# A change to a kernel

A Trainium2 kernel in raw Bass. Each change is traced through the code before it is run; then its result is given, and at the end why.

## The inputs

The reference program's inputs, by name, type and shape:

~~~text
x: float32 [8, 128, 144]
cond_1152: float32 [8, 144]
L0_cond_P: float32 [144, 64]
L0_cond_W: float32 [2016, 144]
L0_cond_b: float32 [2016]
L1_cond_W_qkv: float32 [144, 432]
L1_cond_b_qkv: float32 [432]
L1_cond_W_proj: float32 [144, 144]
L1_cond_b_proj: float32 [144]
L1_cond_W_fc1: float32 [144, 576]
L1_cond_b_fc1: float32 [576]
L1_cond_W_fc2: float32 [576, 144]
L1_cond_b_fc2: float32 [144]
L1_cond_W_ada: float32 [144, 864]
L1_cond_b_ada: float32 [864]
L2_cond_ln1_w: float32 [144]
L2_cond_ln1_b: float32 [144]
L2_cond_wq: float32 [144, 144]
L2_cond_wk: float32 [144, 144]
L2_cond_wv: float32 [144, 144]
L2_cond_wo: float32 [144, 144]
L2_cond_wo_b: float32 [144]
L2_cond_ln2_w: float32 [144]
L2_cond_ln2_b: float32 [144]
L2_cond_fc1_w: float32 [144, 576]
L2_cond_fc1_b: float32 [576]
L2_cond_fc2_w: float32 [576, 144]
L2_cond_fc2_b: float32 [144]
L2_cond_ada_w: float32 [144, 864]
L2_cond_ada_b: float32 [864]
L3_cond_g1: float32 [1]
L3_cond_g2: float32 [1]
L3_cond_qkv_w: float32 [432, 144]
L3_cond_qkv_b: float32 [432]
L3_cond_qg: float32 [1]
L3_cond_kg: float32 [1]
L3_cond_proj_w: float32 [144, 144]
L3_cond_proj_b: float32 [144]
L3_cond_fc1_w: float32 [576, 144]
L3_cond_fc1_b: float32 [576]
L3_cond_fc2_w: float32 [144, 576]
L3_cond_fc2_b: float32 [144]
L3_cond_ada_w: float32 [864, 144]
L3_cond_ada_b: float32 [864]
~~~

## The kernel

This version passes the check below. Parts that the changes do not touch are left out, as marked.

~~~python
from contextlib import ExitStack
import numpy as np
import concourse.bass as bass
from concourse import mybir
F32 = mybir.dt.float32
BF16 = mybir.dt.bfloat16
U32 = mybir.dt.uint32
I32 = mybir.dt.int32
ALU = mybir.AluOpType
ACT = mybir.ActivationFunctionType
AX_X = mybir.AxisListType.X
B, T, C = 8, 128, 144
D = 64
CT = C - 128
KT = CT + 1
# ... lines 16 to 21 stand in the diff
Q1, Q2, Q3 = slice(1, 6, 2), slice(0, 3, 2), slice(4, 5)
# ... lines 23 to 29 stand in the diff
LN_EPS = [1e-6, 1e-5, 0.0]
RSQRT_SEED = 1597463007.0
# ... lines 32 to 36 left out
VISITS = LAYERS * B
# ... lines 38 to 52 left out
def program(nc, t, out, spread_mods):
    ctx = ExitStack()
    with ctx:
        def sb(name, shape, dt=F32):
            return ctx.enter_context(nc.sbuf_tensor(name, shape, dt))
        def sem(name):
            return ctx.enter_context(nc.semaphore(name))
        x = sb("x", [T, B, C])
        x_t, x_u = sb("x_t", [128, B * T]), sb("x_u", [CT, B * T])
        c_t, c_u = sb("c_t", [128, B]), sb("c_u", [KT, B])
        e_t, e_u = sb("e_t", [128, B]), sb("e_u", [KT, B])
        s_t, s_u = sb("s_t", [128, B]), sb("s_u", [KT, B])
        p_t, p_u, pT = sb("p_t", [128, D]), sb("p_u", [CT, D]), sb("pT", [D, C])
        skw_t, skw_r = sb("skw_t", [128, D * D]), sb("skw_r", [128, D * D])
# ... lines 67 to 76 stand in the diff
        adaw_u = [sb(f"adaw_u{l}", [KT, 6 * C]) for l in range(LAYERS)]
        aff_t = sb("aff_t", [128, 6])
        aff_u = sb("aff_u", [B, 2, 3, CT])
        qkg = sb("qkg", [T, 2])
        ident = sb("ident", [128, 128])
# ... lines 82 to 87 left out
        half, nhalf = sb("half", [32, 1]), sb("nhalf", [T, 2])
# ... lines 89 to 112 left out
        brief = sb("brief", [128, 6, B * D])
# ... lines 114 to 116 left out
        ef = [brief[0:D, 4:6, :].rearrange("p f (b d) -> p f b d", b=B), sb("ef1", [D, 2, B, D])[:]]
        mod_t = sb("mod_t", [128, LAYERS, 4, B])
        mod_w = sb("mod_w", [128, B])
# ... lines 120 to 126 stand in the diff
        vare, rstd = sb("vare", [T, 2, 2]), sb("rstd", [T, 2, 2])
        msq = sb("msq", [T, 2, 2])
# ... lines 129 to 131 left out
        mT_t, mT_u = sb("mT_t", [128, 2, T]), sb("mT_u", [KS, 2, T], BF16)
        tail = [[sb(f"tail{k}{h}", [T, CT]) for h in range(2)] for k in range(2)]
        tailp = [[sb(f"tailp{k}{h}", [T, SLOTS, KT], BF16) for h in range(2)] for k in range(2)]
        qk = [sb(f"qk{h}", [T, 2, H, HD]) for h in range(2)]
        sq = sb("sq", [T, 2 * H, HD])
        ssq, hy, ny, my = sb("ssq", [T, 2, H]), sb("hy", [T, 2, H]), sb("ny", [T, 2, H]), sb("my", [T, 2, H])
        res = [sb(f"res{h}", [T, 2, H, HD]) for h in range(2)]
# ... lines 139 to 145 left out
        v_aug = [tile.rearrange("p (h r) -> p h r", h=H)
                 for tile in (brief[:, 4, :], brief[:, 5, :], sb("v_aug2", [T, H * 32])[:])]
        nmax = sb("nmax", [T, 2, H])
# ... lines 149 to 157 stand in the diff
        ps = ctx.enter_context(nc.psum_tensor("ps", [128, 8, 512], F32))
        ld = {n: sem("ld_" + n) for n in ("cond", "p", "skw", "x", "misc", "ada0", "ada1", "ada2",
# ... lines 160 to 162 left out
        pool_step = sem("pool_step")
        dve_step = sem("dve_step")
        early_consts = sem("early_consts")
# ... lines 166 to 177 left out
        tail_cast, tail_left, tailw_ready = sem("tail_cast"), sem("tail_left"), sem("tailw_ready")
        act_step = sem("act_step")
        tailp_ready, tail2p_ready = sem("tailp_ready"), sem("tail2p_ready")
        table_used = sem("table_used")
        var1, rstd1 = sem("var1"), sem("rstd1")
        var2, rstd2 = sem("var2"), sem("rstd2")
        ln_ready, ln2_ready = sem("ln_ready"), sem("ln2_ready")
        hT_full, hT_ready = sem("hT_full"), sem("hT_ready")
# ... lines 186 to 191 stand in the diff
        s_full, max_ready = sem("s_full"), sem("max_ready")
        nmp_ready, mT_full, nmT_ready = sem("nmp_ready"), sem("mT_full"), sem("nmT_ready")
        sT_full, prob_ready, prob_used = sem("sT_full"), sem("prob_ready"), sem("prob_used")
        o_raw_ready, back_full, o_n_ready = sem("o_raw_ready"), sem("back_full"), sem("o_n_ready")
        oT_full, oT_ready = sem("oT_full"), sem("oT_ready")
        proj_full, att_ready, att_added = sem("proj_full"), sem("att_ready"), sem("att_added")
        fc1_full, hid_ready = sem("fc1_full"), sem("hid_ready")
        fc2_full, mlp_ready, mlp_added = sem("fc2_full"), sem("mlp_ready"), sem("mlp_added")
# ... lines 200 to 210 left out
        def _(sp):
            def load(dst, src, s):
                sp.dma_start(dst, src).then_inc(ld[s], 16)
# ... lines 214 to 231 left out
            load(aff_u[:], t["aff_u"], "misc")
            load(qkg[:], t["qkg"], "misc")
# ... lines 234 to 240 stand in the diff
            sp.wait_ge(gmod_ready, LAYERS)
            sp.dma_start(spread_mods, gmod_b[:]).then_inc(gmod_stored, 16)
            sp.wait_ge(gmod_stored, 16)
            for l in range(LAYERS):
                if l == 1:
# ... lines 246 to 252 stand in the diff
        def mlp_step(slot, lag):
            m = (slot - lag) // 2
            return m if slot >= lag and (slot - lag) % 2 == 0 and m < STEPS else None
# ... lines 256 to 258 left out
        def _(pool):
            g = nc.gpsimd
            n = [0]
            def step(ins):
                n[0] += 1
                ins.then_inc(pool_step, 1)
                pool.wait_ge(pool_step, n[0])
# ... lines 266 to 315 left out
            for h in range(2):
                for k in range(2):
# ... lines 318 to 324 stand in the diff
                for k in range(2):
                    mul, add = mod_t[:, l, 2 * k + 1, :], mod_t[:, l, 2 * k, :]
# ... lines 327 to 339 left out
            def tail_parts(kind, v, input_ready, used, done):
# ... lines 341 to 352 left out
                step(g.tensor_tensor(y[:], y[:], m[:, 0:CT], ALU.add))
                step(g.tensor_copy(p[:, Q1, 0:CT], again(Q1)))
# ... lines 355 to 378 stand in the diff
            loaded(act, "cond")
            a.activation(e_t[:], c_t[:], ACT.Exp, scale=-1.0)
            a.activation(e_u[0:CT, :], c_u[0:CT, :], ACT.Exp, scale=-1.0).then_inc(silu_e, 1)
# ... lines 382 to 429 left out
            for l in range(LAYERS):
                act.wait_ge(tail_left, LAYERS + l + 1)
                a.activation(tailw[:, l, :], tails[:, l, :], ACT.Copy).then_inc(tailw_ready, 1)
            act.wait_ge(gram_read, 2)
            a.activation(sel[:], one_h[:].rearrange("p (h o) -> p h o", o=1).broadcast_to([128, H, 128]),
# ... lines 435 to 450 stand in the diff
                    act.wait_ge(qk_normed, 2 * (v - 2 * B) + k + 1)
                src = qk[h][:, k, :, :] if l == 2 else \
                    ps[:, 1, k * C:(k + 1) * C].rearrange("p (h d) -> p h d", d=HD)
                src = src.rearrange("p h (o d) -> p h o d", o=1).broadcast_to([T, H, 3, HD])
                dst = parts[k][h][:, :, 0:HROWS].rearrange("p h (s d) -> p h s d", d=HD)[:, :, (Q1, K1)[k], :]
                a.activation(dst, src, ACT.Copy).then_inc(first_parts, 1)
            def k_out(v):
                act.wait_ge(kT_full, v + 1)
                if v >= 2:
                    act.wait_ge(sT_full, 4 * (v - 2) + 4)
                for n in (0, 4):
                    a.activation(qkT[1][v % 2][:, n:n + 4, :].rearrange("p k t -> p (k t)"),
                                 ps[:, 7, :].bitcast(BF16)[:, n * T:(n + 4) * T], ACT.Copy).then_inc(kT_ready, 1)
            def exps(v, g):
                act.wait_ge(sT_full, 4 * v + g + 1)
                if v >= 1:
                    act.wait_ge(prob_used, 4 * (v - 1) + g + 1)
                a.activation(prob[g].rearrange("p i t -> p (i t)"), ps[:, 2 + g % 2, :], ACT.Exp,
                             scale=SCALE).then_inc(prob_ready, 1)
# ... lines 470 to 476 left out
            def bring_table(f):
                if tables[0]:
                    act.wait_ge(table_used, tables[0])
                tables[0] += 1
                a.activation(table_out[:], half[:], f).then_inc(table_used, 1)
            def gelu(m, r):
                f = ACT.Gelu if m // (B // 2) == 1 else ACT.Gelu_apprx_tanh
                if m >= 1:
                    act.wait_ge(fc2_full, m)
                act.wait_ge(fc1_full, 3 * m + r + 1)
                rows, n = (128, 2) if r < 2 else (64, 1)
# ... lines 488 to 539 stand in the diff
                return pe.matmul(o, lhsT, rhs, start=start, stop=stop, skip_group_check=True)
# ... lines 541 to 653 left out
            def refill(bk, s_, count):
                pe.wait_ge(*reader[bk])
                reader[bk] = (s_, count)
# ... lines 657 to 663 stand in the diff
                o = refill(0, hT_ready, v + 1)
                pe.wait_ge(ln_ready, v + 1)
                pe.transpose(o[:, 0:T], ln[0][v % 2][:, 0:128], ident[:])
                pe.wait_ge(tailp_ready, v + 1)
                turn_parts(o.bitcast(BF16)[0:KS, 2 * T:3 * T], tailp[0][v % 2]).then_inc(hT_full, 1)
            def h2_turn(m):
                o = refill(0, h2T_ready, 2 * m + 2)
                for h in range(2):
                    pe.wait_ge(ln2_ready, 2 * m + h + 1)
                    pe.transpose(o[:, h * T:(h + 1) * T], ln[1][h][:, 0:128], ident[:])
                for h in range(2):
                    pe.wait_ge(tail2p_ready, 2 * m + h + 1)
                    i = turn_parts(o.bitcast(BF16)[0:KS, (4 + h) * T:(5 + h) * T], tailp[1][h])
                i.then_inc(h2T_full, 1)
            def qkv(v):
# ... lines 679 to 684 stand in the diff
                mm(o[:, 0:3 * C], hT_t[h][:], qkvw_t[l][:], True, False)
                mm(o[:, 0:3 * C], hT_u[h][:], tailw[:, l, 0:3 * C], False, True).then_inc(qkv_full, 1)
            def fc1(m, r):
                l = m // (B // 2)
                o = refill(FC1_BANKS[r], hid_ready, 3 * m + r + 1)
# ... lines 690 to 699 stand in the diff
                if h == 0:
                    refill(5, mlp_ready, m + 1)
                    pe.wait_ge(hid_ready, 3 * m + 3)
                for c in range(FFC):
                    rows = 128 if c < 4 else 65
                    i = mm(ps[:, 5, h * C:(h + 1) * C], hid[0:rows, c, h, :], fc2w[l][0:rows, c, :], c == 0, c == FFC - 1)
                if h == 1:
# ... lines 707 to 713 stand in the diff
                i.then_inc((qT_full, kT_full)[k], 1)
# ... lines 715 to 721 left out
            def scores(v, g):
# ... lines 723 to 731 left out
            def max_turn(v):
                o = refill(7, nmT_ready, v + 1).bitcast(BF16)
                pe.wait_ge(nmp_ready, v + 1)
                pe.transpose(o[:, 0:T], nmp[v % 2][:], identb[:]).then_inc(mT_full, 1)
# ... lines 736 to 747 left out
            def pv(v, g):
                if g == 0:
                    refill(4, o_raw_ready, v + 1)
                    pe.wait_ge(v_ready, v + 1)
                pe.wait_ge(prob_ready, 4 * v + g + 1)
                for n in range(4):
                    i = mm(ps[32 * n:32 * n + 32, 4, g * T:(g + 1) * T], v_aug[v % 3][:, head_of(g, n), :], prob[g][:, n, :])
                i.then_inc(prob_used, 1)
            def o_back(v):
                o = refill(4, o_n_ready, v + 1)
                pe.wait_ge(o_raw_ready, v + 1)
                for g in range(4):
                    i = pe.transpose(o[:, g * T:(g + 1) * T], o_raw[v % 2][:, g, :], ident[:])
                i.then_inc(back_full, 1)
            def o_turn(v):
                o = refill(4, oT_ready, v + 1)
                pe.wait_ge(o_n_ready, v + 1)
                turn(o, o_n[v % 2]).then_inc(oT_full, 1)
            def proj(v):
# ... lines 767 to 774 stand in the diff
            qkv(0)
            h_turn(1)
            for slot in range(VISITS + 4):
# ... lines 778 to 823 stand in the diff
            n = [0]
            def did(ins):
                n[0] += 1
                ins.then_inc(dve_step, 1)
                return n[0]
            def need(count):
                dve.wait_ge(dve_step, count)
# ... lines 831 to 836 left out
            k = did(d.reciprocal(e_u[0:CT, :], e_u[0:CT, :]))
            need(k)
# ... lines 839 to 845 stand in the diff
            dve.wait_ge(early_consts, 2)
            d.tensor_copy(elim[:, :, 0:D], ps[0:32, 7, 0:2 * D].rearrange("p (q d) -> p q d", q=2)).then_inc(gram_read, 1)
# ... lines 848 to 991 left out
            def h_out(v):
                dve.wait_ge(hT_full, v + 1)
                if v >= 2:
                    dve.wait_ge(qkv_full, v - 1)
                modulated(v, 0)
                d.tensor_copy(hT_u[v % 2][:], ps[:, 0, :].bitcast(BF16)[0:KS, 2 * T:3 * T]).then_inc(hT_ready, 1)
            def h2_out(m):
                dve.wait_ge(h2T_full, m + 1)
                if m >= 1:
                    dve.wait_ge(fc1_full, 3 * m)
                d.tensor_copy(mT_u[:].rearrange("p h t -> p (h t)"),
                              ps[:, 0, :].bitcast(BF16)[0:KS, 4 * T:6 * T]).then_inc(h2T_ready, 1)
                modulated(2 * m, 1)
                modulated(2 * m + 1, 1).then_inc(h2T_ready, 1)
# ... lines 1006 to 1077 stand in the diff
                    dve.wait_ge(sT_full, 4 * (v - 2) + 4)
                for n in (0, 4):
                    d.tensor_copy(qkT[0][v % 2][:, n:n + 4, :].rearrange("p k t -> p (k t)"),
                                  ps[:, 6, :].bitcast(BF16)[:, n * T:(n + 4) * T]).then_inc(qT_ready, 1)
            def maxima(v, g):
                dve.wait_ge(s_full, 4 * v + g + 1)
                first = head_of(g, 0)
                d.tensor_reduce(nmax[:, v % 2, first:first + 7:2], ps[:, 6 + g % 2, :].rearrange("p (i t) -> p i t", i=4),
                                AX_X, ALU.max, negate=True).then_inc(max_ready, 1)
# ... lines 1087 to 1095 left out
            def max_out(v):
                dve.wait_ge(mT_full, v + 1)
                if v >= 2:
                    dve.wait_ge(sT_full, 4 * (v - 2) + 4)
                d.tensor_copy(nmT[v % 2][:], ps[:, 7, :].bitcast(BF16)[:, 0:T]).then_inc(nmT_ready, 1)
# ... lines 1101 to 1111 left out
            def gated(v):
                h, l, b = v % 2, v // B, v % B
                dve.wait_ge(proj_full, v + 1)
                if b == 0:
                    loaded(dve, f"gmod{l}")
                if v >= 2:
                    dve.wait_ge(att_added, v - 1)
                d.tensor_tensor(attd[h], ps[:, 4, 0:C], gmod[:, l, b, 0:C], ALU.mult).then_inc(att_ready, 1)
            def mlp_out(m):
# ... lines 1121 to 1135 stand in the diff
                if v >= 2:
                    dve.wait_ge(hT_full, v - 1)
                normalise(0, v, ln_ready)
# ... lines 1139 to 1149 left out
            dve.wait_ge(mods_ready, 1)
            dve.wait_ge(pre_read, pre_reads[-1])
# ... lines 1152 to 1205 stand in the diff
    f = {k: np.asarray(v) for k, v in inputs.items()}
    def rows(w, b=None):
        return np.concatenate([w, np.zeros((1, w.shape[1]), np.float32) if b is None else b[None, :]], axis=0)
# ... lines 1209 to 1213 left out
    order = np.concatenate([np.arange(HD) + HD * head_of(g, i) for g in range(4) for i in range(4)])
    p = f["L0_cond_P"]
# ... lines 1216 to 1221 stand in the diff
        return np.concatenate([p_.reshape(C + 1, -1) for p_ in parts], axis=1)
    qkv = [rows(f["L1_cond_W_qkv"], f["L1_cond_b_qkv"]),
           rows(np.concatenate([f["L2_cond_wq"], f["L2_cond_wk"], f["L2_cond_wv"]], axis=1)),
           rows(f["L3_cond_qkv_w"].T, f["L3_cond_qkv_b"])]
    fc1 = [rows(f["L1_cond_W_fc1"], f["L1_cond_b_fc1"]), rows(f["L2_cond_fc1_w"], f["L2_cond_fc1_b"]),
           rows(f["L3_cond_fc1_w"].T, f["L3_cond_fc1_b"])]
    a = {
# ... lines 1229 to 1236 left out
        "tmask": np.repeat(np.array([[-1, 0], [-1, 0], [0, 0], [0, 0], [0, 0], [-1, -1]], np.float32), KT, axis=0),
        "qkg": np.stack([np.broadcast_to(f["L3_cond_qg"], (T,)), np.broadcast_to(f["L3_cond_kg"], (T,))], axis=1),
# ... lines 1239 to 1251 stand in the diff
    nc = bacc.Bacc("TRN2", target_bir_lowering=False, num_devices=1)
# ... lines 1253 to 1262 left out
~~~

## The check

Each version is built for the chip and then run in the instruction-level simulator with its race detector on. The run must end, and the outputs must be finite and agree with the reference within bounds. A version can fail by a data race, a semaphore race, a deadlock, NaN or inf, wrong values, a read of memory that it has not written, or a refusal by the build. The simulator fills memory that was never written with NaN and refuses most reads of bytes that still belong to an earlier tile.

## Change 1, to the kernel above

~~~diff
--- before.py
+++ after.py
@@ -16,6 +16,7 @@
 H, HD = 16, 9
 FF = 4 * C
 FFC = 5
+FFP = 128 * FFC
 LAYERS = 3
 SLOTS = 6
 HROWS = SLOTS * HD
@@ -23,7 +24,8 @@
 K1, K2, K3 = slice(2, 5), slice(0, 2), slice(5, 6)
 KS = SLOTS * KT
 GM = 2 * C + 4 * CT
-WSPLIT = (3 * C + FF) // 4
+NTAIL = 3 * C + FFP
+WSPLIT = NTAIL // 4
 SCALE = float(HD) ** -0.5
 SQUARINGS = 7
 STEPS = LAYERS * B // 2
@@ -67,10 +69,10 @@
         skw_u = skw_r[0:KT, :]
         qkvw_t = [sb(f"qkvw_t{l}", [128, 3 * C]) for l in range(LAYERS)]
         projw_t = [sb(f"projw_t{l}", [128, C]) for l in range(LAYERS)]
-        projw_u = [sb(f"projw_u{l}", [KT, C]) for l in range(LAYERS)]
-        fc1w_t = [sb(f"fc1w_t{l}", [128, FF]) for l in range(LAYERS)]
-        tails = sb("tails", [KS, LAYERS, 3 * C + FF])
-        tailw = sb("tailw", [KS, LAYERS, 3 * C + FF], BF16)
+        projw_u = [sb(f"projw_u{l}", [128, C]) for l in range(LAYERS)]
+        fc1w_t = [sb(f"fc1w_t{l}", [128, FFP]) for l in range(LAYERS)]
+        tails = sb("tails", [KS, LAYERS, NTAIL])
+        tailw = sb("tailw", [KS, LAYERS, NTAIL], BF16)
         tmask = sb("tmask", [KS, 2])
         fc2w = [sb(f"fc2w{l}", [128, FFC, C]) for l in range(LAYERS)]
         adaw_t = [sb(f"adaw_t{l}", [128, 6 * C]) for l in range(LAYERS)]
@@ -120,7 +122,7 @@
         gmod_b = sb("gmod_b", [B, LAYERS, GM])
         gmod = sb("gmod", [T, LAYERS, B, GM])
         mod_v = sb("mod_v", [B, 2, CT])
-        tprod = gmod[0:KS, 1:3, :, :].rearrange("p l b g -> p (l b g)")[:, 0:LAYERS * (3 * C + FF)].rearrange(
+        tprod = gmod[0:KS, 1:3, :, :].rearrange("p l b g -> p (l b g)")[:, 0:LAYERS * NTAIL].rearrange(
             "p (l n) -> p l n", l=LAYERS)
         st6 = sb("st6", [T, 2, 2, 6])
         st2 = sb("st2", [T, 2, 2, 2])
@@ -149,9 +151,8 @@
         nmp = [sb(f"nmp{h}", [T, 128], BF16) for h in range(2)]
         nmT = [sb(f"nmT{h}", [128, T], BF16) for h in range(2)]
         orec = [sb(f"orec{h}", [T, H]) for h in range(2)]
-        o_n = [sb(f"o_n{h}", [T, C + 1]) for h in range(2)]
-        oT_t = [sb(f"oT_t{h}", [128, T]) for h in range(2)]
-        oT_u = [sb(f"oT_u{h}", [KT, T]) for h in range(2)]
+        o_n = [x_t[:, 256 * h:256 * h + 256] for h in range(2)]
+        oT = [x_t[:, 512 + 256 * h:768 + 256 * h].rearrange("p (k t) -> p k t", k=2) for h in range(2)]
         n_far = 4 * n_qkT + n_hid
         attd = [skw_r[:, n_far + h * C:n_far + (h + 1) * C] for h in range(2)]
         mlpd = skw_r[:, n_far + 2 * C:n_far + 4 * C].rearrange("p (h c) -> p h c", h=2)
@@ -186,6 +187,7 @@
         h2T_full, h2T_ready = sem("h2T_full"), sem("h2T_ready")
         qkv_full, qkv_read = sem("qkv_full"), sem("qkv_read")
         v_ready, squared, qk_normed = sem("v_ready"), sem("squared"), sem("qk_normed")
+        ssq_ready, norm_ready = sem("ssq_ready"), sem("norm_ready")
         first_parts, parts_ready = sem("first_parts"), sem("parts_ready")
         qT_full, qT_ready = sem("qT_full"), sem("qT_ready")
         kT_full, kT_ready = sem("kT_full"), sem("kT_ready")
@@ -234,7 +236,7 @@
             for l in range(LAYERS):
                 load(qkvw_t[l][:], t[f"qkv{l}"][0:128, :], f"blk{l}")
                 load(projw_t[l][:], t[f"proj{l}"][0:128, :], f"blk{l}")
-                load(projw_u[l][:], t[f"proj{l}"][128:C + 1, :], f"blk{l}")
+                load(projw_u[l][:], t[f"proj{l}"][128:256, :], f"blk{l}")
                 load(fc1w_t[l][:], t[f"fc1{l}"][0:128, :], f"blk{l}")
                 load(fc2w[l][:, 0:4, :], t[f"fc2{l}"][0:512, :].rearrange("(c p) n -> p c n", p=128), f"blk{l}")
                 load(fc2w[l][0:65, 4, :], t[f"fc2{l}"][512:FF + 1, :], f"blk{l}")
@@ -246,7 +248,7 @@
                     sp.wait_ge(tail_left, 2 * LAYERS)
                 load(gmod[:, l, :, :], spread_mods[:, l, :].partition_broadcast(T), f"gmod{l}")
             for pair in range(B // 2):
-                sp.wait_ge(mlp_added, 2 * (STEPS - B // 2 + pair) + 2)
+                sp.wait_ge(mlp_added, STEPS - B // 2 + pair + 1)
                 sp.dma_start(out[:, 2 * pair:2 * pair + 2, :], x[:, 2 * pair:2 * pair + 2, :]).then_inc(stored, 16)
             sp.wait_ge(stored, 16 * (B // 2))
         FC1_BANKS = (5, 0, 5)
@@ -318,7 +320,10 @@
                     g.memset(parts[k][h][:, :, HROWS:64], 0.0)
             for h in range(3):
                 g.memset(v_aug[h][:, :, HD:HD + 1], 1.0)
-                i = g.memset(v_aug[h][:, :, HD + 1:32], 0.0)
+                g.memset(v_aug[h][:, :, HD + 1:32], 0.0)
+            for h in range(2):
+                g.memset(o_n[h][:, C:C + 1], 1.0)
+                i = g.memset(o_n[h][:, C + 1:256], 0.0)
             i.then_inc(slots_zeroed, 1)
             loaded(pool, "misc")
             for l in range(LAYERS):
@@ -355,24 +360,73 @@
                 step(g.tensor_tensor(y[:], y[:], p[:, 1, 0:CT], ALU.subtract))
                 step(g.tensor_copy(p[:, Q2, 0:CT], again(Q2)))
                 g.tensor_tensor(p[:, 4, 0:CT], y[:], p[:, 0, 0:CT], ALU.subtract).then_inc(done, 1)
-            for slot in range(-2, VISITS + 3):
-                m = mlp_step(slot, 3)
-                v, u = slot + 2, slot - 2
-                if 0 <= u < VISITS:
-                    pool.wait_ge(att_ready, u + 1)
-                    g.tensor_tensor(x[:, u % B, :], x[:, u % B, :], attd[u % 2], ALU.add).then_inc(att_added, 1)
-                if v < VISITS:
-                    pool.wait_ge(var1, v + 1)
-                    h = v % 2
-                    g.tensor_tensor(rstd[:, 0, h:h + 1], vare[:, 0, h:h + 1], nhalf[:, 0:1], ALU.pow).then_inc(rstd1, 1)
-                if m is not None:
-                    pool.wait_ge(var2, m + 1)
-                    g.tensor_tensor(rstd[:, 1, :], vare[:, 1, :], nhalf[:], ALU.pow).then_inc(rstd2, 1)
-                if v < VISITS:
-                    tail_parts(0, v, (ln_ready, v + 1), (hT_full, v - 1) if v >= 2 else None, tailp_ready)
-                if m is not None:
-                    for n_ in (2 * m, 2 * m + 1):
-                        tail_parts(1, n_, (ln2_ready, n_ + 1), (h2T_full, m) if m >= 1 else None, tail2p_ready)
+            def attention_add(u):
+                pool.wait_ge(att_ready, u + 1)
+                g.tensor_tensor(x[:, u % B, :], x[:, u % B, :], attd[u % 2], ALU.add).then_inc(att_added, 1)
+            def first_deviation(v):
+                pool.wait_ge(var1, v + 1)
+                h = v % 2
+                g.tensor_tensor(rstd[:, 0, h:h + 1], vare[:, 0, h:h + 1], nhalf[:, 0:1], ALU.pow).then_inc(rstd1, 1)
+            def first_tail(v):
+                tail_parts(0, v, (ln_ready, v + 1), (hT_full, v - 1) if v >= 2 else None, tailp_ready)
+            def second_deviation(m):
+                pool.wait_ge(var2, m + 1)
+                g.tensor_tensor(rstd[:, 1, :], vare[:, 1, :], nhalf[:], ALU.pow).then_inc(rstd2, 1)
+            def second_tail(m):
+                for n_ in (2 * m, 2 * m + 1):
+                    tail_parts(1, n_, (ln2_ready, n_ + 1), (h2T_full, m) if m >= 1 else None, tail2p_ready)
+            def mlp_add(m):
+                b = 2 * m % B
+                pool.wait_ge(mlp_ready, m + 1)
+                g.tensor_tensor(x[:, b:b + 2, :], x[:, b:b + 2, :], mlpd, ALU.add).then_inc(mlp_added, 1)
+            def inverse_norms(v):
+                pool.wait_ge(ssq_ready, v - 2 * B + 1)
+                if v > 2 * B:
+                    pool.wait_ge(qk_normed, 2 * (v - 2 * B))
+                step(g.tensor_scalar(ssq[:], ssq[:], 1e-24, None, ALU.max))
+                step(g.tensor_scalar(ny[:].bitcast(I32), ssq[:].bitcast(I32), -0.5, RSQRT_SEED, ALU.mult, ALU.add))
+                step(g.tensor_tensor(my[:], ny[:], ny[:], ALU.mult))
+                step(g.tensor_tensor(my[:], my[:], ssq[:], ALU.mult))
+                step(g.tensor_scalar(hy[:], my[:], -10.0 / 3.0, None, ALU.add))
+                step(g.tensor_tensor(my[:], my[:], hy[:], ALU.mult))
+                step(g.tensor_scalar(my[:], my[:], 5.0, None, ALU.add))
+                step(g.tensor_tensor(ny[:], my[:], ny[:], ALU.mult))
+                step(g.tensor_tensor(my[:], ny[:], ny[:], ALU.mult))
+                for kk in range(2):
+                    i = g.tensor_scalar(hy[:, kk, :], ny[:, kk, :], 3.0 / 8.0 * float(HD) ** 0.5, qkg[:, kk:kk + 1],
+                                        ALU.mult, ALU.mult)
+                step(i)
+                step(g.tensor_tensor(my[:], my[:], ssq[:], ALU.mult))
+                step(g.tensor_scalar(my[:], my[:], -0.5 * (3.0 / 8.0) ** 2, 1.5, ALU.mult, ALU.add))
+                g.tensor_tensor(ny[:], my[:], hy[:], ALU.mult).then_inc(norm_ready, 1)
+            for v in range(2):
+                first_deviation(v)
+                first_tail(v)
+            for slot in range(VISITS + 4):
+                v, u = slot, slot - 2
+                new, third = v < VISITS, v + 1 < VISITS and (v + 1) // B == 2
+                m_norm, m_add = mlp_step(slot, 3), mlp_step(slot, 5)
+                if v + 2 < VISITS:
+                    first_deviation(v + 2)
+                if slot % 2 == 0:
+                    if third:
+                        inverse_norms(v + 1)
+                    if v + 2 < VISITS:
+                        first_tail(v + 2)
+                    if 0 <= u < VISITS:
+                        attention_add(u)
+                else:
+                    if v + 2 < VISITS:
+                        first_tail(v + 2)
+                    if 0 <= u < VISITS:
+                        attention_add(u)
+                    if third:
+                        inverse_norms(v + 1)
+                    if m_norm is not None:
+                        second_deviation(m_norm)
+                        second_tail(m_norm)
+                    if m_add is not None:
+                        mlp_add(m_add)
         @block.scalar
         def _(act):
             a = nc.scalar
@@ -435,16 +489,20 @@
                          ACT.Copy).then_inc(sel_ready, 1)
             def v_out(v):
                 act.wait_ge(qkv_full, v + 1)
+                if v >= 1:
+                    act.wait_ge(qkv_read, v + 1)
                 if v >= 3:
                     act.wait_ge(prob_used, 4 * (v - 3) + 4)
                 a.activation(v_aug[v % 3][:, :, 0:HD], ps[:, 1, 2 * C:3 * C].rearrange("p (h d) -> p h d", d=HD),
                              ACT.Copy).then_inc(v_ready, 1)
             def squares(v):
+                act.wait_ge(qkv_full, v + 1)
                 if v % B >= 1:
                     act.wait_ge(qk_normed, 2 * (v - 2 * B))
                 a.activation(sq[:], ps[:, 1, 0:2 * C].rearrange("p (k d) -> p k d", d=HD), ACT.Square).then_inc(squared, 1)
             def first(v, k):
                 h, l = v % 2, v // B
+                act.wait_ge(qkv_full, v + 1)
                 if v >= 2:
                     act.wait_ge((qT_full, kT_full)[k], v - 1)
                 if l == 2:
@@ -488,52 +546,63 @@
                 a.activation(hid[0:rows, 2 * r:2 * r + n, :, :].rearrange("p c h t -> p (c h t)"),
                              ps[0:rows, FC1_BANKS[r], 0:n * 2 * T], f).then_inc(hid_ready, 1)
             def o_T(v):
-                h = v % 2
                 act.wait_ge(oT_full, v + 1)
                 if v >= 2:
                     act.wait_ge(proj_full, v - 1)
-                a.activation(oT_t[h][:], ps[:, 4, 0:T], ACT.Copy)
-                a.activation(oT_u[h][:], ps[0:KT, 4, T:2 * T], ACT.Copy).then_inc(oT_ready, 1)
+                a.activation(oT[v % 2].rearrange("p k t -> p (k t)"), ps[:, 4, 0:2 * T], ACT.Copy).then_inc(oT_ready, 1)
             act.wait_ge(late_consts, 1)
             act.wait_ge(slots_zeroed, 1)
             v_out(0)
             first(0, 0)
             first(0, 1)
             for slot in range(VISITS + 4):
-                v, w = slot, slot - 1
+                v, w, u = slot, slot - 1, slot - 2
                 new, old = v < VISITS, 0 <= w < VISITS
-                m = mlp_step(slot, 4)
-                coming, third = v + 1 < VISITS, (v + 1) // B == 2
-                if new:
-                    k_out(v)
-                if 0 <= slot - 2 < VISITS:
-                    o_T(slot - 2)
+                coming, third = v + 1 < VISITS, v + 1 < VISITS and (v + 1) // B == 2
+                m_fc1, m_fc2 = mlp_step(slot, 4), mlp_step(slot, 5)
+                if slot % 2 == 0:
+                    if old:
+                        exps(w, 0)
+                        exps(w, 1)
+                    if 0 < v < VISITS:
+                        v_out(v)
+                    if new:
+                        k_out(v)
+                    if third:
+                        squares(v + 1)
+                    if 0 <= u < VISITS:
+                        o_T(u)
+                    if old:
+                        exps(w, 2)
+                        exps(w, 3)
+                    if m_fc1 is not None:
+                        bring_table(ACT.Gelu if m_fc1 // (B // 2) == 1 else ACT.Gelu_apprx_tanh)
+                        gelu(m_fc1, 0)
+                else:
+                    if m_fc2 is not None:
+                        gelu(m_fc2, 1)
+                    if new:
+                        v_out(v)
+                    if m_fc2 is not None:
+                        gelu(m_fc2, 2)
+                    if new:
+                        k_out(v)
+                    if third:
+                        squares(v + 1)
+                    if 0 <= u < VISITS:
+                        o_T(u)
+                    if m_fc2 is not None and m_fc2 < STEPS - 1:
+                        bring_table(ACT.Exp)
+                    if old:
+                        exps(w, 0)
+                        exps(w, 1)
+                        exps(w, 2)
+                        exps(w, 3)
                 if coming:
-                    v_out(v + 1)
-                if coming and third:
-                    squares(v + 1)
-                if old:
-                    exps(w, 0)
-                if coming and not third:
                     first(v + 1, 0)
                     first(v + 1, 1)
                 if old:
-                    exps(w, 1)
-                    exps(w, 2)
-                if coming and third:
-                    first(v + 1, 0)
-                    first(v + 1, 1)
-                if old:
-                    exps(w, 3)
-                if m is not None:
-                    bring_table(ACT.Gelu if m // (B // 2) == 1 else ACT.Gelu_apprx_tanh)
-                if old:
                     o_out(w)
-                if m is not None:
-                    gelu(m, 0)
-                    gelu(m, 1)
-                    gelu(m, 2)
-                    bring_table(ACT.Exp)
         @block.tensor
         def _(pe):
             def mm(o, lhsT, rhs, start=True, stop=True):
@@ -657,7 +726,7 @@
                 return ps[:, bk, :]
             def turn(o, src):
                 pe.transpose(o[:, 0:T], src[:, 0:128], ident[:])
-                return pe.transpose(o[0:KT, T:2 * T], src[:, 128:C + 1], ident[:])
+                return pe.transpose(o[:, T:2 * T], src[:, 128:256], ident[:])
             def turn_parts(o, src):
                 return pe.transpose(o, src[:].rearrange("p s c -> p (s c)"), identb[:])
             def h_turn(v):
@@ -679,6 +748,8 @@
                 h, l = v % 2, v // B
                 o = refill(1, qkv_read, v + 1)
                 pe.wait_ge(hT_ready, v + 1)
+                if v >= 1:
+                    pe.wait_ge(v_ready, v)
                 if v % B < 2:
                     loaded(pe, f"blk{l}")
                     pe.wait_ge(tailw_ready, l + 1)
@@ -690,10 +761,9 @@
                 if r == 0:
                     pe.wait_ge(h2T_ready, 2 * m + 2)
                 for c in range(2 * r, min(2 * r + 2, FFC)):
-                    rows = 128 if c < 4 else 64
-                    oo = o[0:rows, (c % 2) * 2 * T:(c % 2 + 1) * 2 * T]
-                    mm(oo, fc1w_t[l][:, c * 128:c * 128 + rows], mT_t[:].rearrange("p h t -> p (h t)"), True, False)
-                    i = mm(oo, tailw[:, l, 3 * C + c * 128:3 * C + c * 128 + rows], mT_u[:].rearrange("p h t -> p (h t)"), False, True)
+                    oo = o[:, (c % 2) * 2 * T:(c % 2 + 1) * 2 * T]
+                    mm(oo, fc1w_t[l][:, c * 128:c * 128 + 128], mT_t[:].rearrange("p h t -> p (h t)"), True, False)
+                    i = mm(oo, tailw[:, l, 3 * C + c * 128:3 * C + c * 128 + 128], mT_u[:].rearrange("p h t -> p (h t)"), False, True)
                 i.then_inc(fc1_full, 1)
             def fc2(m, h):
                 l = m // (B // 2)
@@ -707,7 +777,7 @@
                     i.then_inc(fc2_full, 1)
             def parts_turn(v, k):
                 o = refill(6 + k, (qT_ready, kT_ready)[k], 2 * v + 2).bitcast(BF16)
-                pe.wait_ge(parts_ready, 2 * v + k + 1)
+                pe.wait_ge(parts_ready, v + 1)
                 for pair in range(H // 2):
                     i = pe.transpose(o[:, pair * T:(pair + 1) * T],
                                      parts[k][v % 2][:, 2 * pair:2 * pair + 2, :].rearrange("p h d -> p (h d)"), identb[:])
@@ -767,8 +837,8 @@
                 h, l = v % 2, v // B
                 o = refill(4, att_ready, v + 1)
                 pe.wait_ge(oT_ready, v + 1)
-                mm(o[:, 0:C], oT_t[h][:], projw_t[l][:], True, False)
-                mm(o[:, 0:C], oT_u[h][:], projw_u[l][:], False, True).then_inc(proj_full, 1)
+                mm(o[:, 0:C], oT[h][:, 0, :], projw_t[l][:], True, False)
+                mm(o[:, 0:C], oT[h][:, 1, :], projw_u[l][:], False, True).then_inc(proj_full, 1)
             pe.wait_ge(late_consts, 1)
             pe.wait_ge(sel_ready, 1)
             h_turn(0)
@@ -778,46 +848,69 @@
                 v, w, u = slot, slot - 1, slot - 2
                 new, old = v < VISITS, 0 <= w < VISITS
                 m_fc1, m_fc2 = mlp_step(slot, 4), mlp_step(slot, 5)
+                if slot % 2 == 0:
+                    if old:
+                        scores_T(w, 0)
+                    if 0 < v < VISITS - 1:
+                        h_turn(v + 1)
+                    if 0 <= u < VISITS:
+                        o_back(u)
+                else:
+                    if 0 <= u < VISITS:
+                        o_back(u)
+                    if m_fc2 is not None:
+                        fc1(m_fc2, 2)
+                    if v + 1 < VISITS:
+                        h_turn(v + 1)
                 if new:
                     parts_turn(v, 0)
                     parts_turn(v, 1)
+                if v + 1 < VISITS:
+                    qkv(v + 1)
                 if 0 <= u < VISITS:
                     o_turn(u)
-                if v + 1 < VISITS:
-                    qkv(v + 1)
-                if m_fc1 is not None:
-                    h2_turn(m_fc1)
-                if old:
-                    scores_T(w, 0)
-                if new:
-                    scores(v, 0)
-                if 0 <= u < VISITS:
-                    proj(u)
-                if m_fc1 is not None:
-                    fc1(m_fc1, 0)
-                if m_fc2 is not None:
-                    fc2(m_fc2, 0)
-                if old:
-                    scores_T(w, 2)
-                    pv(w, 0)
-                    pv(w, 1)
-                if new:
-                    scores(v, 2)
-                if old:
-                    pv(w, 2)
-                    pv(w, 3)
-                if m_fc1 is not None:
-                    fc1(m_fc1, 1)
-                if m_fc2 is not None:
-                    fc2(m_fc2, 1)
-                if old:
-                    o_back(w)
-                if v + 2 < VISITS:
-                    h_turn(v + 2)
-                if new:
-                    max_turn(v)
-                if m_fc1 is not None:
-                    fc1(m_fc1, 2)
+                if slot % 2 == 0:
+                    if m_fc1 is not None:
+                        h2_turn(m_fc1)
+                    if new:
+                        scores(v, 0)
+                    if old:
+                        scores_T(w, 2)
+                    if 0 <= u < VISITS:
+                        proj(u)
+                    if m_fc1 is not None:
+                        fc1(m_fc1, 0)
+                    if new:
+                        scores(v, 2)
+                    if old:
+                        for g in range(4):
+                            pv(w, g)
+                    if m_fc1 is not None:
+                        fc1(m_fc1, 1)
+                    if new:
+                        max_turn(v)
+                else:
+                    if old:
+                        scores_T(w, 0)
+                    if new:
+                        scores(v, 0)
+                    if 0 <= u < VISITS:
+                        proj(u)
+                    if m_fc2 is not None:
+                        fc2(m_fc2, 0)
+                    if new:
+                        scores(v, 2)
+                    if old:
+                        scores_T(w, 2)
+                        pv(w, 0)
+                        pv(w, 1)
+                    if m_fc2 is not None:
+                        fc2(m_fc2, 1)
+                    if new:
+                        max_turn(v)
+                    if old:
+                        pv(w, 2)
+                        pv(w, 3)
         @block.vector
         def _(dve):
             d = nc.vector
@@ -839,7 +932,6 @@
             d.tensor_tensor(s_t[:], c_t[:], e_t[:], ALU.mult)
             d.tensor_tensor(s_u[0:CT, :], c_u[0:CT, :], e_u[0:CT, :], ALU.mult).then_inc(silu_ready, 1)
             for h in range(2):
-                d.memset(o_n[h][:, C:C + 1], 1.0)
                 i = d.memset(nmp[h][:], 0.0)
             i.then_inc(late_consts, 1)
             dve.wait_ge(gram_full, 1)
@@ -1006,72 +1098,35 @@
             def of_slots(k, h, slots):
                 return parts[k][h][:, :, 0:HROWS].rearrange("p h (s d) -> p h s d", d=HD)[:, :, slots, :]
             def norms(v):
-                more = v + 1 < VISITS
-                h = slice((v + 1) % 2, (v + 1) % 2 + 1)
                 dve.wait_ge(squared, v - 2 * B + 1)
-                k = did(d.tensor_reduce(ssq[:].rearrange("p k h -> p (k h)"), sq[:], AX_X, ALU.add))
-                if more:
-                    dve.wait_ge(mlp_added, 2 * ((v + 1 - B) // 2) + 2)
-                    k_stats = did(d.bn_stats(st6[:, 0, (v + 1) % 2, :], x[:, (v + 1) % B, :]))
-                need(k)
-                k = did(d.tensor_scalar(ssq[:], ssq[:], 1e-24, None, ALU.max))
-                if more:
-                    need(k_stats)
-                    k_aggr = did(d.bn_aggr(st2[:, 0, (v + 1) % 2, :], st6[:, 0, (v + 1) % 2, :]))
-                need(k)
-                k = did(d.tensor_scalar(ny[:].bitcast(I32), ssq[:].bitcast(I32), -0.5, RSQRT_SEED, ALU.mult, ALU.add))
-                if more:
-                    need(k_aggr)
-                    k_msq = did(d.scalar_tensor_tensor(out=msq[:, 0, h], in0=st2[:, 0, h, 0], scalar=st2[:, 0, h, 0],
-                                                       in1=st2[:, 0, h, 1], op0=ALU.mult, op1=ALU.add))
-                need(k)
-                k = did(d.tensor_tensor(my[:], ny[:], ny[:], ALU.mult))
-                if more:
-                    need(k_msq)
-                    d.tensor_scalar(vare[:, 0, h], msq[:, 0, h], 1e-24 / C, None, ALU.max).then_inc(var1, 1)
-                need(k)
-                need(did(d.tensor_tensor(my[:], my[:], ssq[:], ALU.mult)))
-                need(did(d.scalar_tensor_tensor(out=my[:], in0=my[:], scalar=-10.0 / 3.0, in1=my[:], op0=ALU.add, op1=ALU.mult)))
-                need(did(d.scalar_tensor_tensor(out=ny[:], in0=my[:], scalar=5.0, in1=ny[:], op0=ALU.add, op1=ALU.mult)))
+                d.tensor_reduce(ssq[:].rearrange("p k h -> p (k h)"), sq[:], AX_X, ALU.add).then_inc(ssq_ready, 1)
             def unit_parts(v):
                 h = v % 2
-                k = did(d.scalar_tensor_tensor(out=my[:], in0=ny[:], scalar=-0.5 * (3.0 / 8.0) ** 2, in1=ny[:],
-                                               op0=ALU.mult, op1=ALU.mult))
-                for kk in range(2):
-                    k2 = did(d.tensor_scalar(hy[:, kk, :], ny[:, kk, :], 3.0 / 8.0 * float(HD) ** 0.5, qkg[:, kk:kk + 1],
-                                             ALU.mult, ALU.mult))
-                need(k)
-                need(did(d.tensor_tensor(my[:], my[:], ssq[:], ALU.mult)))
-                need(k2)
-                need(did(d.scalar_tensor_tensor(out=ny[:], in0=my[:], scalar=1.5, in1=hy[:], op0=ALU.add, op1=ALU.mult)))
+                dve.wait_ge(norm_ready, v - 2 * B + 1)
                 if v - 2 * B >= 2:
                     dve.wait_ge(first_parts, 2 * (v - 2) + 2)
                 for kk in range(2):
                     fac = ny[:, kk, :].rearrange("p (h o) -> p h o", o=1).broadcast_to([T, H, HD])
                     src = ps[:, 1, kk * C:(kk + 1) * C].rearrange("p (h d) -> p h d", d=HD)
                     d.tensor_tensor(qk[h][:, kk, :, :], src, fac, ALU.mult).then_inc(qk_normed, 1)
+            flat_parts = brief[:].rearrange("p a n -> p (a n)").bitcast(BF16)
+            def both(h, slot, more):
+                at, stride = 1024 * h + HD * slot, 2048 + HD * more
+                return flat_parts[:, at:at + 2 * stride].rearrange("p (k n) -> p k n", k=2)[:, :, 0:1024].rearrange(
+                    "p k (h n) -> p k h n", h=H)[:, :, :, 0:HD]
             def split(v):
                 h, l = v % 2, v // B
-                firsts, seconds = (slice(1, 2), slice(2, 3)), (slice(0, 1), slice(0, 1))
-                for k in range(2):
-                    dve.wait_ge(first_parts, 2 * v + (k + 1 if l == 2 else 2))
-                    if l == 2:
-                        dve.wait_ge(qk_normed, 2 * (v - 2 * B) + k + 1)
-                    src = qk[h][:, k, :, :] if l == 2 else \
-                        ps[:, 1, k * C:(k + 1) * C].rearrange("p (h d) -> p h d", d=HD)
-                    i = d.tensor_tensor(res[h][:, k, :, :], src, of_slots(k, h, firsts[k])[:, :, 0, :], ALU.subtract)
-                    if k == 0:
-                        did(i)
-                    else:
-                        i.then_inc(qkv_read, 1)
+                dve.wait_ge(first_parts, 2 * v + 2)
+                if l == 2:
+                    dve.wait_ge(qk_normed, 2 * (v - 2 * B) + 2)
+                src = qk[h][:] if l == 2 else ps[:, 1, 0:2 * C].rearrange("p (k h d) -> p k h d", k=2, d=HD)
+                d.tensor_tensor(res[h][:], src, both(h, 3, 0), ALU.subtract).then_inc(qkv_read, 1)
                 dve.wait_ge(qkv_read, v + 1)
                 for k, slots in ((0, Q2), (1, K2)):
                     src = res[h][:, k, :, :].rearrange("p h (o d) -> p h o d", o=1).broadcast_to([T, H, 2, HD])
                     c = did(d.tensor_copy(of_slots(k, h, slots), src))
                 need(c)
-                for k, slots in ((0, Q3), (1, K3)):
-                    d.tensor_tensor(of_slots(k, h, slots)[:, :, 0, :], res[h][:, k, :, :], of_slots(k, h, seconds[k])[:, :, 0, :],
-                                    ALU.subtract).then_inc(parts_ready, 1)
+                d.tensor_tensor(both(h, 4, 1), res[h][:], both(h, 0, 0), ALU.subtract).then_inc(parts_ready, 1)
             def q_out(v):
                 dve.wait_ge(qT_full, v + 1)
                 if v >= 2:
@@ -1121,15 +1176,12 @@
                 l, b = m // (B // 2), 2 * m % B
                 dve.wait_ge(fc2_full, m + 1)
                 if m >= 1:
-                    dve.wait_ge(mlp_added, 2 * m)
+                    dve.wait_ge(mlp_added, m)
                 d.tensor_tensor(mlpd, ps[:, 5, 0:2 * C].rearrange("p (h c) -> p h c", h=2), gmod[:, l, b:b + 2, C:2 * C],
                                 ALU.mult).then_inc(mlp_ready, 1)
-                dve.wait_ge(mlp_ready, m + 1)
-                for h in range(2):
-                    d.tensor_tensor(x[:, b + h, :], x[:, b + h, :], mlpd[:, h, :], ALU.add).then_inc(mlp_added, 1)
             def next_input(v):
                 if v >= B:
-                    dve.wait_ge(mlp_added, 2 * ((v - B) // 2) + 2)
+                    dve.wait_ge(mlp_added, (v - B) // 2 + 1)
                 variances(0, [v], var1)
             def next_normal(v):
                 dve.wait_ge(rstd1, v + 1)
@@ -1152,54 +1204,84 @@
             h_out(0)
             h_out(1)
             split(0)
-            for slot in range(VISITS + 4):
-                v, w = slot, slot - 1
-                new, old = v < VISITS, 0 <= w < VISITS
-                m_norm, m_fc1, m_out = mlp_step(slot, 3), mlp_step(slot, 4), mlp_step(slot, 5)
-                if new:
-                    q_out(v)
-                if m_fc1 is not None:
-                    h2_out(m_fc1)
-                third = v + 1 < VISITS and (v + 1) // B == 2
-                if third:
-                    maxima(v, 0)
-                    norms(v + 1)
-                elif v + 2 < VISITS:
-                    next_input(v + 2)
-                if 0 <= slot - 2 < VISITS:
-                    gated(slot - 2)
-                if third:
-                    maxima(v, 1)
-                    unit_parts(v + 1)
-                elif new:
-                    maxima(v, 0)
-                if m_norm is not None:
-                    dve.wait_ge(att_added, 2 * m_norm + 2)
-                    variances(1, [2 * m_norm, 2 * m_norm + 1], var2)
-                if new and not third:
-                    maxima(v, 1)
-                if v + 2 < VISITS:
-                    next_normal(v + 2)
-                if v + 1 < VISITS:
-                    split(v + 1)
-                if m_norm is not None:
-                    dve.wait_ge(rstd2, m_norm + 1)
-                    if m_norm >= 1:
-                        dve.wait_ge(h2T_full, m_norm)
-                    for u in (2 * m_norm, 2 * m_norm + 1):
-                        normalise(1, u, ln2_ready)
-                if new:
-                    maxima(v, 2)
-                    maxima(v, 3)
-                    max_parts(v)
-                if v + 2 < VISITS:
-                    h_out(v + 2)
-                if new:
-                    max_out(v)
-                if old:
-                    attended(w)
-                if m_out is not None:
-                    mlp_out(m_out)
+            def second_input(m):
+                dve.wait_ge(att_added, 2 * m + 2)
+                variances(1, [2 * m, 2 * m + 1], var2)
+            def second_normal(m):
+                dve.wait_ge(rstd2, m + 1)
+                if m >= 1:
+                    dve.wait_ge(h2T_full, m)
+                for v in (2 * m, 2 * m + 1):
+                    normalise(1, v, ln2_ready)
+            for slot in range(VISITS + 5):
+                v, u = slot, slot - 2
+                new, third = v < VISITS, v + 1 < VISITS and (v + 1) // B == 2
+                m_norm, m_fc1, m_out = mlp_step(slot, 3), mlp_step(slot, 4), mlp_step(slot, 6)
+                if slot % 2 == 0:
+                    if 0 < v < VISITS - 1:
+                        h_out(v + 1)
+                    if m_out is not None:
+                        mlp_out(m_out)
+                    if 0 <= u < VISITS:
+                        attended(u)
+                    if new:
+                        q_out(v)
+                    if third:
+                        norms(v + 1)
+                    if v + 2 < VISITS:
+                        next_input(v + 2)
+                    if m_fc1 is not None:
+                        h2_out(m_fc1)
+                    if new:
+                        maxima(v, 0)
+                        maxima(v, 1)
+                    if 0 <= u < VISITS:
+                        gated(u)
+                    if v + 2 < VISITS:
+                        next_normal(v + 2)
+                    if new:
+                        maxima(v, 2)
+                    if third:
+                        unit_parts(v + 1)
+                    if new:
+                        maxima(v, 3)
+                        max_parts(v)
+                    if v + 1 < VISITS:
+                        split(v + 1)
+                    if new:
+                        max_out(v)
+                else:
+                    if v + 2 < VISITS:
+                        next_input(v + 2)
+                    if v + 1 < VISITS:
+                        h_out(v + 1)
+                    if 0 <= u < VISITS:
+                        attended(u)
+                    if v + 2 < VISITS:
+                        next_normal(v + 2)
+                    if new:
+                        q_out(v)
+                    if third:
+                        norms(v + 1)
+                    if new:
+                        maxima(v, 0)
+                        maxima(v, 1)
+                    if 0 <= u < VISITS:
+                        gated(u)
+                    if m_norm is not None:
+                        second_input(m_norm)
+                    if new:
+                        maxima(v, 2)
+                        maxima(v, 3)
+                        max_parts(v)
+                    if third:
+                        unit_parts(v + 1)
+                    if m_norm is not None:
+                        second_normal(m_norm)
+                    if new:
+                        max_out(v)
+                    if v + 1 < VISITS:
+                        split(v + 1)
 def kernel(**inputs):
     import concourse.bacc as bacc
     from concourse.bass_utils import run_bass_kernel_spmd
@@ -1216,6 +1298,10 @@
     vec = lambda v: np.broadcast_to(v, (C,))
     aff = np.stack([f["L2_cond_ln1_w"], f["L2_cond_ln1_b"], f["L2_cond_ln2_w"], f["L2_cond_ln2_b"],
                     vec(f["L3_cond_g1"]), vec(f["L3_cond_g2"])], axis=1)
+    def wide(w):
+        return np.concatenate([w, np.zeros((w.shape[0], FFP - FF), np.float32)], axis=1)
+    def tall(w):
+        return np.concatenate([w, np.zeros((256 - w.shape[0], w.shape[1]), np.float32)], axis=0)
     def modulation(w, b):
         w = rows(w, b).reshape(C + 1, 6, C)
         parts = [w[:, [2, 5], :], w[:, [0, 1, 3, 4], 128:C], w[:, [0, 1, 3, 4], 0:128]]
@@ -1239,13 +1325,14 @@
         "ada0": modulation(f["L1_cond_W_ada"], f["L1_cond_b_ada"]),
         "ada1": modulation(f["L2_cond_ada_w"], f["L2_cond_ada_b"]),
         "ada2": modulation(f["L3_cond_ada_w"].T, f["L3_cond_ada_b"]),
-        "proj0": rows(f["L1_cond_W_proj"][order], f["L1_cond_b_proj"]),
-        "proj1": rows(f["L2_cond_wo"][order], f["L2_cond_wo_b"]),
-        "proj2": rows(f["L3_cond_proj_w"].T[order], f["L3_cond_proj_b"]),
+        "proj0": tall(rows(f["L1_cond_W_proj"][order], f["L1_cond_b_proj"])),
+        "proj1": tall(rows(f["L2_cond_wo"][order], f["L2_cond_wo_b"])),
+        "proj2": tall(rows(f["L3_cond_proj_w"].T[order], f["L3_cond_proj_b"])),
         "fc20": rows(f["L1_cond_W_fc2"], f["L1_cond_b_fc2"]),
         "fc21": rows(f["L2_cond_fc2_w"], f["L2_cond_fc2_b"]),
         "fc22": rows(f["L3_cond_fc2_w"].T, f["L3_cond_fc2_b"]),
     }
+    fc1 = [wide(w) for w in fc1]
     for l in range(LAYERS):
         a[f"qkv{l}"], a[f"fc1{l}"] = qkv[l][0:128], fc1[l][0:128]
         a[f"tail{l}"] = np.tile(np.concatenate([qkv[l][128:], fc1[l][128:]], axis=1), (SLOTS, 1))
~~~

### Trace

1. Diff, in order.
 - FFP = 640, NTAIL = 432 + 640 = 1072, WSPLIT = 268. `fc1w_t`, `tails`, `tailw` and `tprod` widen; `projw_u` gets 128 rows.
 - `o_n` and `oT` become views of `x_t`. New semaphores are `ssq_ready` and `norm_ready`.
 - SP loads `proj` rows 128:256; its output wait counts one `mlp_added` per pair.
 - Pool sets the `o_n` padding, runs `inverse_norms` and adds the MLP result into `x`.
 - ACT gets a parity-split order, a wider `o_T`, and more waits in `v_out`, `squares` and `first`.
 - PE gets full-width `turn`, `fc1` and `proj`, a `v_ready` wait in `qkv`, one `parts_ready` per visit, and a new order with `o_back(u)` one slot later.
 - DVE shortens `norms`, merges `split` through `both`, defers `mlp_out` to lag 6 and is reordered.
 - The host adds `wide` and `tall`.

2. Space and shapes. Removed per partition: 2·145·4 + 2·512 + 2·512 = 3208 bytes. Added: 768 (`tails`) + 384 (`tailw`) + 768 (`fc1w_t`) = 1920. Use shrinks. `tprod` needs 3·1072 = 3216 elements, and `gmod[:, 1:3]` holds 2·8·352 = 5632. The views of `x_t` end at 512 + 256 + 256 = 1024 = B·T, disjoint.

3. Do the padded matmuls keep the values? `g.memset(o_n[h][:, C:C + 1], 1.0)` puts the one in column 144, which `turn` moves to row 16 of the second chunk. `projw_u` row 16 is host row 144, the bias. Columns 145:256 are zero, and `tall` gives zero rows. `oT` is wholly written by `ps[:, 4, 0:2 * T]`. In `fc1`, chunk 4 yields 64 additional rows, but `gelu` still copies 64 and `fc2` reads 65, the last set elsewhere as before. `fc1 = [wide(w) ...]` precedes the uses. Values hold.

4. Is the `o_n` padding ordered before PE reads it? PE does not wait on `slots_zeroed`. ACT executes `act.wait_ge(slots_zeroed, 1)` before `v_out(0)`, whose `v_ready` PE awaits in `qkv(1)` at slot 0; `o_turn(0)` comes at slot 2. Ordered transitively.

5. Can the memsets hit `x_t` while the preamble still reads it? The neighbouring memsets of `parts` and `v_aug` overwrite `brief`, including the home of `ef[0]`, so Pool must already sit behind some preamble reads. Whether that covers every reader of `x_t` lies in omitted lines, so this stays a residual.

6. `both`. A slab is 512 fp32 = 1024 bf16. With `at = 1024*h + 9*slot` and stride 2048, k=1 lands two slabs on, agreeing with `parts[k][h]` at slab 2k+h (layout line omitted). Slot 3 lies in Q1 = 1,3,5 and K1 = 2,3,4. Slot 0 lies in Q2 and K2. `both(h, 4, 1)` gives slot 4 for Q3 and slot 5 for K3. Largest end: 1024 + 36 + 2·2057 = 5174 of 6144. The operands have three free dimensions, like the existing copies. `first_parts` 2v+2 covers both writes.

7. Bank 1, where the Trainium skill's PSUM page makes overlap of two engines an error. ACT `v_out(v)` waits `qkv_read` v+1, so the DVE subtraction is over. ACT `first` precedes `split` through `first_parts`. `squares` precedes `unit_parts` via `squared`, `ssq_ready`, `norm_ready`. PE `qkv(v+1)` waits `qkv_read` v+1 and `v_ready` v+1. All readers are covered.

8. `inverse_norms`. Old `my=(my-10/3)*my`, `ny=(my+5)*ny` becomes four steps with the same result; the last Newton step matches too. The operands are SBUF, legal for Pool. `qkg` was loaded under `misc`, awaited by Pool. `ny` reuse waits `qk_normed` 2(v-16). DVE rewrites `ssq` only after having awaited the previous `norm_ready`. The first `hy` write lacks its own increment, but each Q7 core runs its instructions in order on its own partitions, and the second write's completion covers all cores.

9. Does MLP timing cycle? Slot 5: ACT runs `gelu(0,1)` and `gelu(0,2)`, PE `fc1(0,2)` and both halves of `fc2(0)`. Pool blocks at the end of slot 5 in `mlp_add(0)` on `mlp_ready` 1. DVE finishes slot 5 using `rstd1` 8, `att_added` 4, `rstd2` 2, all issued earlier by Pool. At slot 6 `h_out(7)` needs `tailp_ready` 8, from Pool's slot 5 before `mlp_add`; then `mlp_out(0)` releases Pool. `next_input(8)` needs `mlp_added` 1: satisfied. Last: m=11 has `fc2` at slot 27, `mlp_add` in Pool slot 27, `mlp_out` in DVE slot 28 of range 29. SP waits for 9..12, matching 12 increments.

10. Even slot, middle trip 18. PE `scores_T(17,0)` lets ACT run `exps(17,0..1)`, then `v_out(18)`. `h_turn(19)` feeds `h_out(19)`, then `qkv(19)`. `o_back(16)` feeds `attended(16)` and `o_turn(16)`. `k_out` and `q_out` feed `scores(18,0)`. `squares(19)` feeds `norms`, then Pool after `first_deviation(20)`, whose input DVE supplies before `unit_parts`. `fc1(7,0)` needs `mlp_ready` 7, from `mlp_out(6)` early in slot 18. `gated(16)` needs `proj(16)`, which depends on `o_T(16)`. `max_parts` precedes `split(19)`, which waits for ACT's `first(19)` after `gelu(7,0)`. No back edge.

11. Odd slot 19. `h_turn(20)` refills bank 0 after `gelu(7,1)`, the first ACT item. `v_out(19)` precedes `qkv(20)`. `second_input(8)` needs `att_added` 18, from `attention_add(17)`, which Pool does before `inverse_norms(20)`. That precedes `second_deviation(8)`, while DVE issues `second_input` before `unit_parts`. `max_turn(19)` needs only `max_parts`. No cycle.

12. Edges. Slot 0 skips `h_turn` and `h_out`, as 0 and 1 are done before; slot 1 turns 2; slot 22 turns 23. `v_out` covers 0, then 1..23 once each. Bank 4 passes pv, `o_back`, `o_turn`, `proj` through `o_raw_ready`, `o_n_ready`, `oT_ready`, `att_ready`. `o_n` reuse follows `gated(u-1)`, which awaited `proj_full` u. Counts fit.

13. `x` on two engines. `mlp_add(m)` follows `mlp_ready`, behind `normalise(1, ...)` on DVE and its `att_added` wait. `next_input` awaits `mlp_added`. `mlpd` is rewritten only after `mlp_added` m. These orders are explicit.

14. Forecast: no fault follows from the printed lines. The riskiest new access is the `o_n` memset over `x_t`: its later readers are closed by `act.wait_ge(slots_zeroed, 1)`, its earlier readers rest on omitted waits. A residual race there is the main alternative; the new layouts and slot orders should otherwise hold.

Verdict before the run: it passes the check (chance of passing: 75 in 100).

### Result

The version passed the check. It also gave the right result on a Trainium2 chip.

## Why change 1 passed

A near version failed with a data race:

~~~text
PsumBankConflict: PSUM bank conflict (core 0): DVE READ(ps) and the earlier Activation READ(ps) both use PSUM bank 1, partitions 0-31, and nothing orders them: the earlier instruction is Activation instruction #60 and engine DVE is only synchronized with Activation instructions through #59.
Prior Instruction I-1558 : ACT Activation wait:S[qkv_full]>=2 out=[dt.float32@brief_set+2560:[[3072, 128], [32, 16], [1, 9]]] in=[dt.float32@ps_set+800:[[4096, 128], [1, 144]], 0, 1, 0] func=ActivationFunctionType.Copy  update:S[v_ready]++1
[cut]
~~~

From that version to this one:

~~~diff
--- before.py
+++ after.py
@@ -490,4 +490,6 @@
             def v_out(v):
                 act.wait_ge(qkv_full, v + 1)
+                if v >= 1:
+                    act.wait_ge(qkv_read, v + 1)
                 if v >= 3:
                     act.wait_ge(prob_used, 4 * (v - 3) + 4)
~~~

The easiest place to break was PSUM bank 1, which ACT and DVE both read. Formerly ACT issued `v_out(v + 1)` before `first(v + 1, ...)`, so DVE's `first_parts` wait in `split` also covered the read in `v_out`. The new ACT order issues `first(1, 0)` and `first(1, 1)` at the end of slot 0 and `v_out(1)` only in slot 1. `dve.wait_ge(first_parts, 2 * v + 2)` therefore no longer covers `v_out`.

The near version ran into exactly this. I-1558 waits `S[qkv_full]>=2` and updates `v_ready`, which makes it `v_out(1)`, Activation #60. DVE was synchronized only through #59, likely `first(1, 1)`. The message does not name the DVE reader; it is likely the subtraction in `split(1)`.

This version adds `act.wait_ge(qkv_read, v + 1)`. That semaphore is incremented by this subtraction, so DVE's bank-1 reads for visit v end before `v_out(v)` starts. `v_out(0)` needs no such wait: it still precedes `first(0, 0)`. PE's refill is held by `qkv_read` and by the new `pe.wait_ge(v_ready, v)`.

The message gives the rule that two engines' reads of one bank need an order. The PSUM page agrees, reporting errors on the chip for overlapping ScalarE and VectorE reads in one bank and quadrant.

The trace in hindsight. The forecast was right. Step 7 decided it, closing the real hazard with `qkv_read` v+1, though it left out `v_out(0)`, which has no such wait and is covered by `first_parts`. Step 14 ranked the `o_n` memset as riskiest; the near run points to bank 1 instead.

Step 11 is false in "`max_turn(19)` needs only `max_parts`": `max_turn` also calls `refill(7, nmT_ready, v + 1)`, which waits on bank 7's last reader. The conclusion stands.

Step 5 rested on left-out lines about earlier `x_t` readers. The detector found no race there, and the chip run gave the right result. Step 6 took the `parts` layout from an omitted line; the correct values support it. Step 12's bank 4 chain also leans on the omitted `attended`.

To carry over. When a reordering moves one engine's read of a PSUM bank behind the instruction whose semaphore used to cover it, check that another wait orders that read against the other engine's reads of the bank, not only against its writes.
